# A change to a kernel

A Trainium2 kernel in raw Bass. Each change is traced through the code before it is run; then its result is given, and at the end why.

## The inputs

The reference program's inputs, by name, type and shape:

~~~text
x: float32 [16, 256, 256]
cond_1024: float32 [16, 256]
L0_cond_Wk: float32 [256, 768]
L0_cond_Wr: float32 [256, 768]
L0_ffn_Wg: float32 [8, 256]
L0_ffn_W1: float32 [8, 256, 1024]
L0_ffn_b1: float32 [8, 1024]
L0_ffn_W2: float32 [8, 1024, 256]
L0_ffn_b2: float32 [8, 256]
L1_cond_conv_b: float32 [256]
L1_cond_Wp: float32 [256, 128]
L1_cond_bp: float32 [128]
L1_cond_Ws: float32 [256, 64]
L1_cond_bs: float32 [64]
L1_cond_A_log: float32 [64]
L1_cond_dt_log: float32 [64]
L1_cond_Wo: float32 [64, 256]
L1_cond_bo: float32 [256]
L1_ffn_wqkv: float32 [2, 256, 1536]
L1_ffn_q_scale: float32 [2, 64]
L1_ffn_k_scale: float32 [2, 64]
L1_ffn_wo: float32 [2, 512, 256]
L1_ffn_ln_g: float32 [2, 256]
L1_ffn_ln_b: float32 [2, 256]
L1_ffn_w1: float32 [2, 256, 1364]
L1_ffn_b1: float32 [2, 1364]
L1_ffn_w2: float32 [2, 682, 256]
L1_ffn_b2: float32 [2, 256]
~~~

## The kernel

This version passes the check below. Parts that the changes do not touch are left out, as marked.

~~~python
import numpy as np
import concourse.bass as bass
from concourse import mybir
from concourse.alu_op_type import AluOpType as ALU
from contextlib import ExitStack
ACT = mybir.ActivationFunctionType
# ... lines 7 to 12 stand in the diff
L = 256
D = 256
T = B * L
P = 128
KD = D // P
def gated_recurrence(nc, ctx, mem, A):
    G = 3 * D
    W_SCALE = 256.0
    xt, hst = mem["xt"], mem["hst"]
    sb = lambda n, s, d: ctx.enter_context(nc.sbuf_tensor(n, s, d))
    pb = lambda n, s: ctx.enter_context(nc.psum_tensor(n, s, F32))
    sem = lambda n: ctx.enter_context(nc.semaphore(n))
    wk32 = sb("wk32", [P, KD, G], F32)
    wr32 = sb("wr32", [P, KD, G], F32)
    wk = [sb("wk_hi", [P, KD, G], F16), sb("wk_lo", [P, KD, G], F16)]
    wr = [sb("wr_hi", [P, KD, G], F16), sb("wr_lo", [P, KD, G], F16)]
    xs = [[sb(f"xs_{h}{p}", [P, KD, B], F16) for h in ("hi", "lo")] for p in range(2)]
    x_now = [sb(f"x_now{p}", [P, KD, B], F32) for p in range(2)]
    hh = [[sb(f"h_{h}{p}", [P, KD, B], F16) for h in ("hi", "lo")] for p in range(2)]
# ... lines 32 to 44 left out
    w_scaled, w_hi, w_split = sem("w_scaled"), sem("w_hi"), sem("w_split")
# ... lines 46 to 74 left out
    def _(pool):
        pool.memset(zero[:, :], 0.0).then_inc(zero_ready, 1)
        pool.wait_ge(zero_ready, 1)
        def split_x(i, t_off, first=False):
# ... lines 79 to 86 left out
            nc.gpsimd.tensor_tensor(xs[par][1][:, :, :], x_now[par][:, :, :], xs[par][0][:, :, :],
                                    ALU.subtract).then_inc(x_split, 1)
        def store_h(i, t):
            pool.wait_ge(h_full_ready, U * i + t + 1)
            nc.gpsimd.tensor_copy(hst[:, :, bass.ds(i * (U * B) + t * B, B)], hf[t % 2][:, :, :]).then_inc(h_stored, 1)
# ... lines 92 to 105 left out
    def _(pe):
# ... lines 107 to 128 left out
        pe.wait_ge(w_split, 2)
# ... lines 130 to 152 left out
    def _(dve):
        dve.wait_ge(w_loaded, 32)
        for n, (w, sc) in enumerate([(wr32, 0.25), (wk32, 0.5)]):
            nc.vector.tensor_scalar(w[:, :, 0:2 * D], w[:, :, 0:2 * D], sc * W_SCALE, None, ALU.mult).then_inc(w_scaled, 1)
            nc.vector.tensor_scalar(w[:, :, 2 * D:G], w[:, :, 2 * D:G], 2 * sc * W_SCALE, None, ALU.mult).then_inc(w_scaled, 1)
            dve.wait_ge(w_scaled, 2 * n + 2)
            wp = (wr, wk)[n]
            nc.vector.tensor_copy(wp[0][:, :, :], w[:, :, :]).then_inc(w_hi, 1)
            dve.wait_ge(w_hi, n + 1)
            nc.vector.tensor_tensor(wp[1][:, :, :], w[:, :, :], wp[0][:, :, :], ALU.subtract).then_inc(w_split, 1)
        dve.wait_ge(c_loaded, 16)
        nc.vector.tensor_scalar(cell[:, :, :], cnd[:, :, :], 2.0, None, ALU.mult).then_inc(cell_ready, 1)
# ... lines 165 to 167 left out
        nc.vector.tensor_tensor(hh[1][1][:, :, :], cell[:, :, :], hh[1][0][:, :, :], ALU.subtract).then_inc(h_split, 1)
        def step(i, t):
# ... lines 170 to 172 left out
            nc.vector.scalar_tensor_tensor(fresh[:, :, :], t_fg[:, 0:2, :], 1.0, t_fg[:, 2:4, :],
                                           ALU.subtract, ALU.mult).then_inc(kept, 1)
            dve.wait_ge(kept, t1)
            nc.vector.scalar_tensor_tensor(cell[:, :, :], keep[:, :, :], 0.5, fresh[:, :, :],
                                           ALU.mult, ALU.subtract).then_inc(cell_ready, 1)
            dve.wait_ge(tc_ready, t1)
            nc.vector.scalar_tensor_tensor(hh[par][0][:, :, :], t_o[:, :, :], 1.0, t_c[:, :, :],
                                           ALU.add, ALU.mult).then_inc(h_hi_ready, 1)
            dve.wait_ge(h_stored, t1)
            nc.vector.scalar_tensor_tensor(hf[par][:, :, :], t_o[:, :, :], 1.0, t_c[:, :, :],
                                           ALU.add, ALU.mult).then_inc(h_full_ready, 1)
            dve.wait_ge(h_full_ready, t1)
            nc.vector.tensor_tensor(hh[par][1][:, :, :], hf[par][:, :, :], hh[par][0][:, :, :],
                                    ALU.subtract).then_inc(h_split, 1)
        dve.sem_inc(h_stored, 2)
# ... lines 188 to 190 left out
E = 8
TOP = 2
HID = 1024
KH = HID // P
CAP = int(round(TOP * T * 1.05 / E))
CHUNK = 360
SUB = CHUNK // 3
CPE = -(-CAP // CHUNK)
STRIDE = CPE * CHUNK
NSLOTS = E * STRIDE
NT = T // P
TT = P // B
DROPPED = 4.0 * NSLOTS
def route(nc, ctx, mem, A):
    sb = lambda n, s, d=F32: ctx.enter_context(nc.sbuf_tensor(n, s, d))
    pb = lambda n, s: ctx.enter_context(nc.psum_tensor(n, s, F32))
    sem = lambda n: ctx.enter_context(nc.semaphore(n))
# ... lines 208 to 271 left out
    def _(dve):
# ... lines 273 to 277 left out
        V = nc.vector
# ... lines 279 to 282 left out
        V.tensor_tensor(dl[:, :, :], lg[:, :, :], over(m1[:, :]), ALU.subtract).then_inc(logit_sub, 1)
# ... lines 284 to 286 left out
        then(V.tensor_tensor(g[:, :, :], ex[:, :, :], over(rs[:, :]), ALU.mult))
        cur = g
        for k in range(TOP):
            then(V.tensor_reduce(gk[:, k, :], cur[:, :, :], AX.X, ALU.max))
            then(V.tensor_tensor(eq[:, :, :], cur[:, :, :], over(gk[:, k, :]), ALU.is_equal))
            then(V.scalar_tensor_tensor(cand[:, :, :], eq[:, :, :], -float(E), iota[:, :, :], ALU.mult, ALU.add))
# ... lines 293 to 296 left out
            if k == 0:
                then(V.scalar_tensor_tensor(rest[:, :, :], eq[:, :, :], -2.0, g[:, :, :], ALU.mult, ALU.add))
# ... lines 299 to 304 left out
        then(V.tensor_tensor_scan(flat(scan[:, :, :]), flat(keepcol[:, :, :]), flat(p_same[:, :, :]), 0.0, ALU.mult, ALU.add))
# ... lines 306 to 311 left out
        then(V.tensor_tensor(cv, cv, bv.unsqueeze(2).broadcast_to([P, E * TOP, NT]), ALU.add))
        then(V.tensor_tensor(cv, cv, hv, ALU.mult))
# ... lines 314 to 316 left out
        then(V.tensor_tensor(cw[:, :, :], gk[:, :, :], fits[:, :, :], ALU.mult))
        then(V.tensor_scalar(off[:, :, :], pos[:, :, :], float(CAP - 1), None, ALU.min))
        then(V.scalar_tensor_tensor(sl[:, :, :], idx[:, :, :], float(STRIDE), off[:, :, :], ALU.mult, ALU.add))
        then(V.tensor_scalar(miss[:, :, :], fits[:, :, :], -DROPPED, DROPPED, ALU.mult, ALU.add))
        then(V.tensor_tensor(miss[:, :, :], miss[:, :, :], sl[:, :, :], ALU.add))
        V.tensor_copy(get[:, :, :], sl[:, :, :]).then_inc(put_ready, 1)
        V.tensor_copy(put[:, :, :], miss[:, :, :]).then_inc(put_ready, 1)
    @blk.gpsimd
    def _(pool):
        pool.wait_ge(put_ready, 2)
        pool.wait_ge(rows_ready, NT)
        for n in range(NT):
            for k in range(TOP):
                nc.gpsimd.indirect_dma_start(slots, bass.IndirectOffsetOnAxis(put[:, k, n:n + 1], 0), rows[:, n, :], None,
                                             bounds_check=NSLOTS - 1, oob_is_err=False).then_inc(scattered, 16)
        pool.wait_ge(scattered, 16 * NT * TOP)
def experts(nc, ctx, mem, A):
    sb = lambda n, s, d=F32: ctx.enter_context(nc.sbuf_tensor(n, s, d))
# ... lines 335 to 380 stand in the diff
            pe.wait_ge(r_in[c % 3], 16 * ((CB // 3) * i + c // 3 + 1))
            for s in range(3):
                for k in range(KD):
                    last = nc.tensor.transpose(p_t[:, k, s * SUB:(s + 1) * SUB], rin[c % 3][:, s, k * P:(k + 1) * P], ident[0:SUB, 0:SUB])
# ... lines 385 to 456 stand in the diff
LP = L + PAD
def combine(nc, ctx, mem, A):
    sb = lambda n, s, d=F32: ctx.enter_context(nc.sbuf_tensor(n, s, d))
    sem = lambda n: ctx.enter_context(nc.semaphore(n))
    ident, ydram, x1, get, cw = mem["ident"], mem["ydram"], mem["x1"], mem["get"], mem["cw"]
    NB = 4
    yk = [[sb(f"yk{k}_{q}", [P, D]) for q in range(NB)] for k in range(TOP)]
    xr = [sb(f"xr{q}", [P, D]) for q in range(NB)]
    half = [sb(f"half{q}", [P, D]) for q in range(2)]
    whole = [sb(f"whole{q}", [P, D]) for q in range(2)]
    p_x = [ctx.enter_context(nc.psum_tensor(f"p_x{q}", [P, KD, P], F32)) for q in range(4)]
    gathered = [sem(f"gathered{q}") for q in range(NB)]
    x_rows = [sem(f"x_rows{q}") for q in range(NB)]
# ... lines 470 to 472 left out
    def _(pool):
        for k in range(KD):
            pool.memset(x1[:, k, :, 0:PAD], 0.0).then_inc(padded, 1)
        for n in range(NT):
            if n >= NB:
                pool.wait_ge(whole_ready, n - NB + 1)
            for k in range(TOP):
                nc.gpsimd.indirect_dma_start(yk[k][n % NB][:, :], None, ydram, bass.IndirectOffsetOnAxis(get[:, k, n:n + 1], 0),
# ... lines 481 to 488 left out
    def _(dve):
        for n in range(NT):
# ... lines 491 to 493 left out
            nc.vector.scalar_tensor_tensor(half[n % 2][:, :], yk[0][q][:, :], cw[:, 0, n:n + 1], xr[q][:, :],
                                           ALU.mult, ALU.add).then_inc(half_ready, 1)
# ... lines 496 to 498 left out
            nc.vector.scalar_tensor_tensor(whole[n % 2][:, :], yk[1][q][:, :], cw[:, 1, n:n + 1], half[n % 2][:, :],
                                           ALU.mult, ALU.add).then_inc(whole_ready, 1)
# ... lines 501 to 519 left out
PAIR = 2
# ... lines 521 to 523 left out
def state_scan(nc, ctx, mem, A):
    sb = lambda n, s, d=F32: ctx.enter_context(nc.sbuf_tensor(n, s, d))
    pb = lambda n, s: ctx.enter_context(nc.psum_tensor(n, s, F32))
    sem = lambda n: ctx.enter_context(nc.semaphore(n))
# ... lines 528 to 570 left out
    def _(act):
# ... lines 572 to 576 left out
        act.activation(sp_l[:, :], sp_e[:, :], ACT.Ln, bias=1.0).then_inc(sp_step, 1)
        act.wait_ge(bias_ready, 1)
        def body(i, q):
            n = 2 * i + q
            act.wait_ge(bc_sum, n + 1)
            act.wait_ge(yy_ready, n + 1)
            nc.scalar.activation(zz[q][:, :], p_bc[q][0:NS, :], ACT.Identity, bias=bias[0:NS, :]).then_inc(z_ready, 1)
            nc.scalar.activation(ct[q][:, :], p_bc[q][NS:P, :], ACT.Tanh, bias=bias[NS:P, :]).then_inc(ct_ready, 1)
            act.wait_ge(z_ready, n + 1)
            nc.scalar.activation(az[:, :], zz[q][:, :], ACT.Abs).then_inc(abs_ready, 1)
            act.wait_ge(abs_ready, n + 1)
            nc.scalar.activation(ez[:, :], az[:, :], ACT.Exp, scale=-1.0).then_inc(exp_ready, 1)
            act.wait_ge(exp_ready, n + 1)
            nc.scalar.activation(lz[q][:, :], ez[:, :], ACT.Ln, bias=1.0).then_inc(ln_ready, 1)
            act.wait_ge(u_sum, n + 1)
            nc.scalar.activation(uu[q][:, :], p_u[q][:, :], ACT.Identity, bias=bs[:, :]).then_inc(u_ready, 1)
        def out(i, q):
            n = 2 * i + q
            for m in range(KD):
                act.wait_ge(x2_sum, 2 * n + m + 2)
                nc.scalar.activation(x2[:, m, bass.ds(n * PAIR, PAIR), 1:LX], p_2[m][:, :, :],
                                     ACT.Identity, bias=bo[:, m:m + 1]).then_inc(x2_ready, 1)
# ... lines 599 to 603 left out
    def _(dve):
        V = nc.vector
        dve.wait_ge(loaded, 16 * LOADS)
        for k in range(TAPS):
            V.tensor_scalar(wpk[:, k, :], wp[:, 1, :], cnd[:, 1, k:k + 1], None, ALU.mult).then_inc(setup, 1)
# ... lines 609 to 614 left out
        V.tensor_scalar(prod[:, :], sp_v[:, 0:1], sp_v[:, 1:2], -1.0, ALU.mult, ALU.mult).then_inc(setup, 1)
# ... lines 616 to 618 left out
        V.tensor_scalar(decay[:, :], decay[:, :], prod[:, 0:1], None, ALU.mult).then_inc(setup, 1)
        dve.wait_ge(bias_sum, 1)
        V.tensor_tensor(bias[:, :], p_b[:, :], bp[:, :], ALU.add).then_inc(bias_ready, 1)
        def convolve(i, q):
            n = 2 * i + q
            for k in range(TAPS):
                a = acc[k % 2]
                if k < 2:
                    if k == 0:
                        V.tensor_scalar(a[0][:, :, :], tap(0, i * 2 + q, k), cnd[:, 0, k:k + 1], cb[:, 0:1], ALU.mult, ALU.add).then_inc(part, 1)
                    else:
                        V.tensor_scalar(a[0][:, :, :], tap(0, i * 2 + q, k), cnd[:, 0, k:k + 1], None, ALU.mult).then_inc(part, 1)
                else:
                    dve.wait_ge(part, TAPS * n + k - 1)
                    V.scalar_tensor_tensor(a[(k // 2) % 2][:, :, :], tap(0, i * 2 + q, k), cnd[:, 0, k:k + 1],
                                           a[1 - (k // 2) % 2][:, :, :], ALU.mult, ALU.add).then_inc(part, 1)
# ... lines 635 to 637 left out
        def step(i, q):
# ... lines 639 to 646 left out
            V.scalar_tensor_tensor(d1[:, :], bt[:, :], sp_v[:, 1:2], uu[q][:, :], ALU.mult, ALU.mult).then_inc(d_ready, 1)
# ... lines 648 to 655 left out
            V.tensor_tensor(yy[q][:, :], st[:, :], ct[q][:, :], ALU.mult).then_inc(yy_ready, 1)
        V.sem_inc(yy_ready, 2)
        V.sem_inc(x2_sum, 1)
# ... lines 659 to 669 left out
    def _(pe):
# ... lines 671 to 689 left out
        pe.sem_inc(x2_ready, 1)
# ... lines 691 to 700 left out
DEPTH = 2
HEADS = 8
DH = 64
INNER = HEADS * DH
WIN = 128
HC = INNER // P
FF = int(D * 4 * 2 / 3)
FK = -(-FF // P)
FSZ = [min(P, FF - c * P) for c in range(FK)]
WINS = L // WIN
NQ = PAIR * WINS
UNITS = PAIR * HEADS
# ... lines 713 to 715 left out
def transformer(nc, ctx, mem, A):
    sb = lambda n, s, d=F32: ctx.enter_context(nc.sbuf_tensor(n, s, d))
    sem = lambda n: ctx.enter_context(nc.semaphore(n))
    x2, ident = mem["x2"], mem["ident"]
    wqkv = sb("wqkv", [P, KD, 3 * INNER]); wo = sb("wo_a", [P, HC, D])
    w1 = sb("w1f", [P, KD, 2 * FF]); w2 = sb("w2f", [P, FK, D])
    b1 = sb("b1f", [P, DEPTH, 2 * FK]); b2 = sb("b2f", [P, DEPTH, KD]); lgb = sb("lgb", [P, DEPTH, 2, KD])
# ... lines 723 to 738 left out
    on = sb("on", [P, NQ, INNER]); oT = sb("oT", [P, HC, C2])
# ... lines 740 to 743 left out
    bank = [ctx.enter_context(nc.psum_tensor(f"bank{q}", [P, 512], F32)) for q in range(8)]
    O_BANKS = [[5, 6], [5, 2]]
    DOWN_BANKS = [7, 6]
    cst_in, cst_ready = sem("tr_cst_in"), sem("tr_cst_ready")
    wqkv_in, wo_in, w1_in, w2_in = sem("wqkv_in"), sem("wo_in"), sem("w1_in"), sem("w2_in")
# ... lines 749 to 755 left out
    s_done, sm_ready, probs_ready, pt_done, pt_out, pv_done = (sem(n) for n in ("s_done", "sm_ready", "probs_ready", "pt_done", "pt_out", "pv_done"))
    rinv_ready, on_ready, o_turned, oT_ready, wo_done, xmid_ready = (sem(n) for n in ("rinv_ready", "on_ready", "o_turned", "oT_ready", "wo_done", "xmid_ready"))
    mean_done, xc_ready, sqx_ready, var_done, lnv_ready, rstd_ready, xn_ready = (sem(n) for n in ("mean_done", "xc_ready", "sqx_ready", "var_done", "lnv_ready", "rstd_ready", "xn_ready"))
    g_done, a_done, g_ready, hh_ready, w2_done, x_done = (sem(n) for n in ("g_done", "a_done", "g_ready", "hh_ready", "w2_done", "x_done"))
    def wait(e, s, v):
        if not isinstance(v, int) or v > 0:
            e.wait_ge(s, v)
# ... lines 763 to 765 left out
    heads = lambda a: a.rearrange("p (h d) -> p h d", h=HEADS)
# ... lines 767 to 775 left out
    def _(sp):
# ... lines 777 to 780 left out
        def load_w1(l):
            sp.dma_start(w1[:, :, :], A["L1_ffn_w1"][l].rearrange("(k p) n -> p k n", p=P)).then_inc(w1_in, 16)
        def load_w2(l):
            full = (FK - 1) * P
            sp.dma_start(w2[:, 0:FK - 1, :], A["L1_ffn_w2"][l][0:full].rearrange("(k p) n -> p k n", p=P)).then_inc(w2_in, 16)
            sp.dma_start(w2[0:FF - full, FK - 1, :], A["L1_ffn_w2"][l][full:FF]).then_inc(w2_in, 16)
# ... lines 787 to 799 left out
        sp.wait_ge(a_done, FK * NP_)
        sp.wait_ge(g_done, FK * NP_)
# ... lines 802 to 805 left out
    def _(pool):
        pool.memset(mean_w[:, :], 1.0 / D).then_inc(cst_ready, 1)
        pool.memset(eps[:, :], 1e-5).then_inc(cst_ready, 1)
        def body(n, att, ffn):
            if att is None:
                return
            l, p = att
            wait(pool, qkv_done, 12 * n)
            if l:
                wait(pool, x_done, 2 * (n - NP_ + 1) + 1)
            for k in range(KD):
                last = nc.gpsimd.tensor_copy(hs[:, k, :, :], x2[:, k, bass.ds(p * PAIR, PAIR), :])
            last.then_inc(hs_ready, 1)
            for m in range(2 * NQ):
                pool.wait_ge(rot_ready, 8 * n + m + 1)
                t = qk[m // 2][m % 2]
                nc.gpsimd.tensor_tensor(t[:, :], t[:, :], rs[m % 2][:, :], ALU.add).then_inc(added, 1)
            pool.wait_ge(rn_ready, n + 1)
            for m in range(2 * NQ):
                pool.wait_ge(added, 8 * n + m + 1)
                t = qk[m // 2][m % 2]
                nc.gpsimd.tensor_tensor(heads(t[:, :]), heads(t[:, :]),
                                        rn[:, m // 2, m % 2, :].unsqueeze(2).broadcast_to([P, HEADS, DH]), ALU.mult).then_inc(normed, 1)
        turns(pool, body)
    @blk.tensor
    def _(pe):
        mm, tr = nc.tensor.matmul, nc.tensor.transpose
        def qkv_products(n):
            pe.wait_ge(hs_ready, n + 1)
            for m in range(3 * NQ):
                t, w = divmod(m, 3)
                if m < 5:
                    wait(pe, *[(xmid_ready, 2 * n), (xmid_ready, 2 * n), (on_ready, 4 * n), (xc_ready, 2 * n), (lnv_ready, n)][m])
# ... lines 839 to 849 left out
        def ffn_up(f):
            pe.wait_ge(xn_ready, 2 * f + 2)
            for c in range(FK):
                for half in (1, 0):
                    if half:
                        if c == 0:
                            pe.wait_ge(on_ready, 4 * f + 4)
                        elif c == 1:
                            pe.wait_ge(x_done, 2 * f + 1)
                        else:
                            pe.wait_ge(g_ready, FK * f + c - 1)
                    else:
                        if c == 0:
                            pe.wait_ge(x_done, 2 * f + 1)
                        else:
                            pe.wait_ge(hh_ready, FK * f + c + 1)
# ... lines 866 to 870 left out
        def ffn_down(f, m, c0, c1, attends=True):
            if c0 == 0:
                pe.wait_ge(hh_ready, FK * f + FK + 1)
                if m == 1:
                    pe.wait_ge(on_ready, 4 * f + 4 + 2) if attends else wait(pe, g_ready, FK * f + FK)
            for c in range(c0, c1):
                last = mm(bank[DOWN_BANKS[m]][:, :], w2[0:FSZ[c], c, m * P:(m + 1) * P], hh[0:FSZ[c], c, :], start=(c == 0), stop=(c == FK - 1))
            if c1 == FK:
                last.then_inc(w2_done, 1)
# ... lines 880 to 889 left out
        def scores(n, u):
            s, h = divmod(u, HEADS)
            if u >= 2:
                pe.wait_ge(sm_ready, UNITS * n + u - 1)
            r = slice(DH * (h % 2), DH * (h % 2) + DH)
            q, k = qkT[0][r, h // 2, :], qkT[1][r, h // 2, :]
            b = s * L
            mm(bank[u % 2][:, 0:WIN], q[:, b:b + WIN], k[:, b:b + WIN], start=True, stop=True)
            mm(bank[u % 2][:, WIN:SC], q[:, b + WIN:b + L], k[:, b:b + L], start=True, stop=True).then_inc(s_done, 1)
        def turn_probs(n, u):
            pe.wait_ge(probs_ready, UNITS * n + u + 1)
            if u >= 2:
                pe.wait_ge(pt_out, UNITS * n + u - 1)
            for c in range(3):
                last = tr(bank[3 + u % 2][:, c * P:(c + 1) * P], pr[u % 3][:, c * P:(c + 1) * P], ident[:, :])
            last.then_inc(pt_done, 1)
        def values(n, u):
            s, h = divmod(u, HEADS)
            pe.wait_ge(pt_out, UNITS * n + u + 1)
            if u == 0:
                wait(pe, g_ready, FK * n)
            if u == HEADS:
                pe.wait_ge(on_ready, 4 * n + 1)
            hd = slice(h * DH, (h + 1) * DH)
            t = pT[u % 2]
            mm(bank[O_BANKS[s][0]][:, hd], t[:, 0, :], vv[2 * s][:, hd], start=True, stop=True)
            mm(bank[O_BANKS[s][1]][:, hd], t[:, 1, :], vv[2 * s][:, hd], start=True, stop=False)
            mm(bank[O_BANKS[s][1]][:, hd], t[:, 2, :], vv[2 * s + 1][:, hd], start=False, stop=True).then_inc(pv_done, 1)
        def turn_o(n, q):
            pe.wait_ge(on_ready, 4 * n + q + 1)
            if q < 2:
                pe.wait_ge(pt_out, UNITS * n + UNITS)
            else:
                pe.wait_ge(oT_ready, 4 * n + q - 1)
            for c in range(HC):
                last = tr(bank[3 + q % 2][:, c * P:(c + 1) * P], on[:, q, c * P:(c + 1) * P], ident[:, :])
            last.then_inc(o_turned, 1)
        def project(n):
            pe.wait_ge(oT_ready, 4 * n + 4)
            pe.wait_ge(sm_ready, UNITS * n + UNITS)
            for m in range(KD):
                for c in range(HC):
                    last = mm(bank[m][:, :], wo[:, c, m * P:(m + 1) * P], oT[:, c, :], start=(c == 0), stop=(c == HC - 1))
                last.then_inc(wo_done, 1)
        def mean(n, p):
            pe.wait_ge(xmid_ready, 2 * n + 2)
            for k in range(KD):
                last = mm(pair(bank[3][:, :]), mean_w[:, :], x_mid(k, p, k), start=(k == 0), stop=(k == KD - 1))
            last.then_inc(mean_done, 1)
        def variance(n):
            pe.wait_ge(sqx_ready, n + 1)
# ... lines 941 to 947 stand in the diff
                if isinstance(n, int):
                    pe.wait_ge(wqkv_in, 16 * (att[0] + 1))
                qkv_products(n)
            if ffn is not None:
                ffn_up(f)
            if att is not None:
                turn_qk(n)
                pe.wait_ge(qkT_ready, 8 * n + 8)
# ... lines 956 to 964 stand in the diff
                        values(n, b - 3)
                turn_o(n, 0)
                turn_o(n, 1)
            elif ffn is not None:
                ffn_down(f, 0, 0, FK, False)
            if att is not None:
                turn_o(n, 2)
                turn_o(n, 3)
# ... lines 973 to 984 stand in the diff
                pe.wait_ge(w1_in, 16 * (att[0] + 1))
                pe.wait_ge(w2_in, 32 * (att[0] + 1))
                if n:
                    pe.wait_ge(x_done, 2 * f + 2)
                for j in range(2 * FK):
                    half, c = divmod(j, FK)
                    o = half * FF + c * P
                    for k in range(KD):
                        last = mm(bank[7][0:FSZ[c], j:j + 1], w1[:, k, o:o + FSZ[c]], lgb[:, att[0], 1, k:k + 1], start=(k == 0), stop=(k == KD - 1))
                last.then_inc(b1_sum, 1)
        pe.wait_ge(cst_ready, 2)
        pe.wait_ge(cst_in, 96)
        pe.sem_inc(w2_done, 1)
        turns(pe, body)
    @blk.scalar
    def _(act):
        S = nc.scalar.activation
        def body(n, att, ffn):
            f = n - 1
            if att is not None:
                wait(act, pv_done, UNITS * n)
                for t in range(NQ):
                    for w in range(2):
                        m = 2 * t + w
                        act.wait_ge(qkv_done, 12 * n + 3 * t + w + 1)
                        wait(act, ss_ready, 8 * n + m - 1)
                        S(sq[m % 2][:, :], bank[QB(3 * t + w)][:, :], ACT.Square).then_inc(sq_ready, 1)
                    act.wait_ge(qkv_done, 12 * n + 3 * t + 3)
                    S(vv[t][:, :], bank[QB(3 * t + 2)][:, :], ACT.Copy).then_inc(v_ready, 1)
                act.wait_ge(ss_ready, 8 * n + 8)
                S(nrm[:, :, :, :], ss[:, :, :, :], ACT.Sqrt).then_inc(nrm_ready, 1)
            if ffn is not None:
                act.wait_ge(b1_ready, ffn[0] + 1)
                for c in range(FK):
                    act.wait_ge(g_done, FK * f + c + 1)
                    act.wait_ge(hh_ready, FK * f + max(c - 1, 0) + 1)
                    S(gg[c % 2][0:FSZ[c], :], bank[5 + c % 2][0:FSZ[c], :], ACT.Gelu, bias=b1e[0:FSZ[c], FK + c:FK + c + 1]).then_inc(g_ready, 1)
            if att is None:
                return
            wait(act, s_done, UNITS * n)
            for m in range(2 * NQ):
                act.wait_ge(qk_turned, 8 * n + m + 1)
                S(qkT[m % 2][:, :, (m // 2) * WIN:(m // 2 + 1) * WIN], bank[1 + m % 4][:, :].rearrange("p (c t) -> p c t", c=HC),
                  ACT.Copy).then_inc(qkT_ready, 1)
            wait(act, on_ready, 4 * n)
            for u in range(UNITS):
                act.wait_ge(sm_ready, UNITS * n + u + 1)
                wait(act, pt_done, UNITS * n + u - 2)
                r = u % 3
                S(pr[r][:, 0:WIN], sm[r][:, 0:WIN], ACT.Exp, scale=-1.0, bias=mx[:, r, 0:1], accum_out=rsum[:, 0, u:u + 1])
                S(pr[r][:, WIN:SC], sm[r][:, WIN:SC], ACT.Exp, scale=-1.0, bias=mx[:, r, 1:2], accum_out=rsum[:, 1, u:u + 1]).then_inc(probs_ready, 1)
            wait(act, wo_done, 2 * n)
            for q in range(NQ):
                act.wait_ge(o_turned, 4 * n + q + 1)
                S(oT[:, :, q * WIN:(q + 1) * WIN], bank[3 + q % 2][:, :].rearrange("p (c t) -> p c t", c=HC), ACT.Copy).then_inc(oT_ready, 1)
            act.wait_ge(xc_ready, 2 * n + 2)
            wait(act, var_done, n)
            S(sqx[:, :, :], xc[:, :, :], ACT.Square).then_inc(sqx_ready, 1)
            act.wait_ge(var_done, n + 1)
            S(lnv[:, :], bank[4][:, :], ACT.Ln, bias=eps[:, :]).then_inc(lnv_ready, 1)
            act.wait_ge(lnv_ready, n + 1)
            wait(act, xn_ready, 2 * n)
            S(rstd[:, :], lnv[:, :], ACT.Exp, scale=-0.5).then_inc(rstd_ready, 1)
# ... lines 1048 to 1050 left out
    def _(dve):
        V = nc.vector
        def tables(l):
            H = DH // 2
            for w in range(2):
                ql = lambda a, b: qks[:, l, w, a:b].unsqueeze(1).broadcast_to([P, WINS, b - a])
                V.tensor_tensor(tab[:, w, 0, :, :], tabs[:, w, 0, :, :], ql(0, DH), ALU.mult)
                V.tensor_tensor(tab[:, w, 1, :, 0:H], tabs[:, w, 1, :, 0:H], ql(H, DH), ALU.mult)
                last = V.tensor_tensor(tab[:, w, 1, :, H:DH], tabs[:, w, 1, :, H:DH], ql(0, H), ALU.mult)
            last.then_inc(tab_ready, 1)
            dve.wait_ge(tab_ready, l + 1)
        def rotate(n, m):
            t, w = divmod(m, 2)
            win = t % WINS
            H = DH // 2
            src = heads(bank[QB(3 * t + w)][:, :])
            dve.wait_ge(sq_ready, 8 * n + m + 1)
            c = lambda a, b, i: tab[:, w, i, win, a:b].unsqueeze(1).broadcast_to([P, HEADS, b - a])
            V.tensor_tensor(heads(qk[t][w][:, :]), src, c(0, DH, 0), ALU.mult)
            wait(dve, added, 8 * n + m - 1)
            o = heads(rs[m % 2][:, :])
            V.tensor_tensor(o[:, :, 0:H], src[:, :, H:DH], c(0, H, 1), ALU.mult)
            V.tensor_tensor(o[:, :, H:DH], src[:, :, 0:H], c(H, DH, 1), ALU.mult).then_inc(rot_ready, 1)
            V.tensor_reduce(ss[:, t, w, :], heads(sq[m % 2][:, :]), AX.X, ALU.add).then_inc(ss_ready, 1)
        def norms(n):
# ... lines 1076 to 1079 left out
            wait(dve, normed, 8 * n)
            V.reciprocal(fl(rn[:, :, :, :]), fl(nrm[:, :, :, :])).then_inc(rinvn_ready, 1)
            dve.wait_ge(rinvn_ready, n + 1)
            V.tensor_scalar(rn[:, :, 0, :], rn[:, :, 0, :], QK_SCALE, None, ALU.mult).then_inc(rn_ready, 1)
        def gate(f, c):
            dve.wait_ge(g_ready, FK * f + c + 1)
            dve.wait_ge(a_done, FK * f + c + 1)
            V.scalar_tensor_tensor(hh[0:FSZ[c], c, :], bank[7][0:FSZ[c], :], b1e[0:FSZ[c], c:c + 1], gg[c % 2][0:FSZ[c], :],
                                   ALU.add, ALU.mult).then_inc(hh_ready, 1)
        def mask_scores(n, u):
            dve.wait_ge(s_done, UNITS * n + u + 1)
            wait(dve, probs_ready, UNITS * n + u - 2)
            dve.sem_inc(s_seen, 1)
            r = u % 3
            for w, (a, b) in enumerate(((0, WIN), (WIN, SC))):
                last = V.tensor_tensor_reduce(out=sm[r][:, a:b], in0=bank[u % 2][:, a:b], in1=mask[:, a:b], scale=-1.0, scalar=3e38,
                                              op0=ALU.add, op1=ALU.min, accum_out=mx[:, r, w:w + 1])
            last.then_inc(sm_ready, 1)
        def probs_out(n, u):
# ... lines 1099 to 1114 stand in the diff
                V.tensor_tensor(x_mid(m, p), pair(bank[m][:, :]), x_mid(m, p), ALU.add).then_inc(xmid_ready, 1)
        def centre(n, p):
            dve.wait_ge(mean_done, n + 1)
            dve.wait_ge(xmid_ready, 2 * n + 2)
            for k in range(KD):
                V.tensor_tensor(pair(xc[:, k, :]), x_mid(k, p, k), pair(bank[3][:, :]), ALU.subtract).then_inc(xc_ready, 1)
        def scale(n, l):
            dve.wait_ge(rstd_ready, n + 1)
            wait(dve, a_done, FK * n)
            for k in range(KD):
                V.scalar_tensor_tensor(xn[:, k, :], xc[:, k, :], lgb[:, l, 0, k:k + 1], rstd[:, :], ALU.mult, ALU.mult).then_inc(xn_ready, 1)
        def finish(f, l, p, m):
            dve.wait_ge(w2_done, 2 * f + m + 2)
            V.scalar_tensor_tensor(x_mid(m, p), pair(bank[DOWN_BANKS[m]][:, :]), b2[:, l, m:m + 1], x_mid(m, p), ALU.add, ALU.add).then_inc(x_done, 1)
        def body(n, att, ffn):
            f = n - 1
            if att is not None:
                if isinstance(n, int):
                    tables(att[0])
                wait(dve, qk_turned, 8 * n)
                for m in range(2 * NQ):
                    rotate(n, m)
                norms(n)
            if ffn is not None:
                dve.wait_ge(w2_done, 2 * f + 1)
                for c in range(FK):
# ... lines 1141 to 1153 stand in the diff
                residual(n, att[1])
                centre(n, att[1])
                scale(n, att[0])
            if ffn is not None:
                finish(f, ffn[0], ffn[1], 1)
            if att is not None and isinstance(n, int):
                dve.wait_ge(b1_sum, att[0] + 1)
                V.tensor_tensor(b1e[:, 0:FK - 1], bank[7][:, 0:FK - 1], b1[:, att[0], 0:FK - 1], ALU.add)
                V.tensor_tensor(b1e[:, FK:2 * FK - 1], bank[7][:, FK:2 * FK - 1], b1[:, att[0], FK:2 * FK - 1], ALU.add)
                z = FSZ[-1]
                V.tensor_tensor(b1e[0:z, FK - 1:2 * FK:FK], bank[7][0:z, FK - 1:2 * FK:FK], b1[0:z, att[0], FK - 1:2 * FK:FK],
                                ALU.add).then_inc(b1_ready, 1)
                dve.wait_ge(b1_ready, att[0] + 1)
        dve.wait_ge(cst_in, 96)
        for s in (x_done, hh_ready):
            dve.sem_inc(s, 1)
        turns(dve, body)
def finish_output(nc, ctx, mem, A):
    sem = lambda n: ctx.enter_context(nc.semaphore(n))
# ... lines 1173 to 1236 left out
def shape_constants():
# ... lines 1238 to 1250 left out
    own, before = np.where(j <= i, 0, NEVER), np.where(j >= i, 0, NEVER)
# ... lines 1252 to 1259 left out
    return {
        "rot_tabs": tabs, "mask": mask, "ident": np.eye(P, dtype=f), "route_masks": routes.transpose(1, 0, 2),
        "iota": np.broadcast_to(np.tile(np.arange(E, dtype=f), NT), (P, NT * E)),
        "keepcol": np.broadcast_to(keepcol.ravel(), (P, E * TOP * NT)),
    }
def layouts(x, cond_1024, L0_ffn_Wg, L0_ffn_b1, L1_cond_conv_b, L1_cond_bp, L1_cond_bs, L1_cond_A_log, L1_cond_dt_log, L1_cond_bo,
            L1_ffn_q_scale, L1_ffn_k_scale, L1_ffn_ln_g, L1_ffn_ln_b, L1_ffn_b1, L1_ffn_b2, **whole):
    cols = lambda a: a.reshape(KD, P).T
    b1 = np.zeros((DEPTH, 2, FK * P), np.float32)
# ... lines 1269 to 1284 left out
    arrays, A = {}, {}
    for name, a in given.items():
        arrays[f"in_{name}"] = np.ascontiguousarray(a)
        A[name] = nc.dram_tensor(f"in_{name}", a.shape, mybir.dt.from_np(a.dtype), kind="ExternalInput").ap()
# ... lines 1289 to 1293 left out
~~~

## The check

Each version is built for the chip and then run in the instruction-level simulator with its race detector on. The run must end, and the outputs must be finite and agree with the reference within bounds. A version can fail by a data race, a semaphore race, a deadlock, NaN or inf, wrong values, a read of memory that it has not written, or a refusal by the build. The simulator fills memory that was never written with NaN and refuses most reads of bytes that still belong to an earlier tile. The race detector takes semaphore waits and drains, with what follows from them, as order. Queue order serves between TensorE's matmuls and transposes, except in the row-tile case below; on another engine it does not order a compute instruction's write after an earlier compute instruction's read, whatever the distance. It also counts as data races, when nothing orders them, two engines on one PSUM bank and 32-partition quadrant, reads included; two matmuls from different row tiles of one tiling mode into one bank and quadrant; and two Pool instructions in which different Q7 cores both read or both write the same 16 partitions, the cores being counted from each operand's start partition. A wait on an engine's compute instruction covers its earlier compute instructions. Most reads of SBUF or PSUM bytes last written under another tensor's name are refused, padding included.

## Change 1, to the kernel above

~~~diff
--- before.py
+++ after.py
@@ -7,6 +7,7 @@
 AX = mybir.AxisListType
 F32 = mybir.dt.float32
 F16 = mybir.dt.float16
+F32R = mybir.dt.float32r
 U32 = mybir.dt.uint32
 I32 = mybir.dt.int32
 B = 16
@@ -335,46 +336,54 @@
     pb = lambda n, s: ctx.enter_context(nc.psum_tensor(n, s, F32))
     sem = lambda n: ctx.enter_context(nc.semaphore(n))
     ident, slots, ydram = mem["ident"], mem["slots"], mem["ydram"]
-    w1 = [sb(f"w1_{q}", [P, KD, HID]) for q in range(2)]
-    w2 = [sb(f"w2_{q}", [P, KH, D]) for q in range(2)]
+    w1_raw, w2_raw = sb("w1_raw", [P, KD, HID]), sb("w2_raw", [P, KH, D])
+    w1 = [[sb(f"w1_{h}{q}", [P, KD, HID], F32R) for h in ("hi", "lo")] for q in range(2)]
+    w2 = [[sb(f"w2_{h}{q}", [P, KH, D], F32R) for h in ("hi", "lo")] for q in range(2)]
     b1 = [sb(f"b1_{q}", [P, KH]) for q in range(2)]
     b2 = [sb(f"b2_{q}", [P, D]) for q in range(2)]
     rin = [sb(f"rin{q}", [SUB, 3, D]) for q in range(3)]
-    xin = sb("xin", [P, KD, CHUNK])
-    hid = sb("hid", [P, KH, CHUNK])
+    xin = [[sb(f"xin_{h}{q}", [P, KD, CHUNK], F32R) for h in ("hi", "lo")] for q in range(2)]
+    gelu = [sb(f"gelu{q}", [P, CHUNK]) for q in range(3)]
+    hid = [[sb(f"hid_{h}{q}", [P, KH, CHUNK], F32R) for h in ("hi", "lo")] for q in range(2)]
     yout = [sb(f"yout{q}", [SUB, 3, D]) for q in range(2)]
     p_t = pb("p_t", [P, KD, 512])
     p_h = [pb(f"p_h{q}", [P, CHUNK]) for q in range(3)]
     p_y = [pb(f"p_y{q}", [SUB, D]) for q in range(3)]
-    w_in = [sem(f"w_in{q}") for q in range(2)]
+    w_in, b_in, w_hi, w_split = [sem("w1_in"), sem("w2_in")], [sem(f"b_in{q}") for q in range(2)], sem("w_hi"), sem("w_split")
     r_in = [sem(f"r_in{q}") for q in range(3)]
-    turned, xin_ready, h_sum, h_ready, y_sum, y_ready = (sem(n) for n in ("turned", "xin_ready", "h_sum", "h_ready", "y_sum", "y_ready"))
+    turned, xin_hi, xin_ready, h_sum, gelu_ready, h_hi, h_ready, y_sum, y_ready = (
+        sem(n) for n in ("turned", "xin_hi", "xin_ready", "h_sum", "gelu_ready", "hid_hi", "h_ready", "y_sum", "y_ready"))
     y_stored = [sem(f"y_stored{q}") for q in range(2)]
     CB = 2 * CPE
     NI = E // 2
     blk = ctx.enter_context(nc.Block())
     sv = slots.rearrange("(a s p) d -> a p s d", p=SUB, s=3)
     yv = ydram.rearrange("(a s p) d -> a p s d", p=SUB, s=3)
+    HALVES = ((0, 0), (0, 1), (1, 0))
     @blk.sync
     def _(sp):
         sp.sem_inc(turned, CB)
+        sp.sem_inc(w_split, 2)
         def weights(i, q):
+            e = i * 2 + q
+            sp.wait_ge(w_split, 2 * e + 2)
+            sp.dma_start(w1_raw[:, :, :], A["L0_ffn_W1"].rearrange("e (k p) n -> e p k n", p=P)[bass.ds(e, 1)].rearrange("o p k n -> (o p) k n")).then_inc(w_in[0], 16)
+            sp.dma_start(w2_raw[:, :, :], A["L0_ffn_W2"].rearrange("e (k p) n -> e p k n", p=P)[bass.ds(e, 1)].rearrange("o p k n -> (o p) k n")).then_inc(w_in[1], 16)
+        def biases(i, q):
+            e = i * 2 + q
             sp.wait_ge(y_ready, 3 * CB * i + 3 * CPE * (q + 1))
-            e = i * 2 + q
-            sp.dma_start(w1[q][:, :, :], A["L0_ffn_W1"].rearrange("e (k p) n -> e p k n", p=P)[bass.ds(e, 1)].rearrange("o p k n -> (o p) k n")).then_inc(w_in[q], 16)
-            sp.dma_start(w2[q][:, :, :], A["L0_ffn_W2"].rearrange("e (k p) n -> e p k n", p=P)[bass.ds(e, 1)].rearrange("o p k n -> (o p) k n")).then_inc(w_in[q], 16)
-            sp.dma_start(b1[q][:, :], A["b1T"][:, bass.ds(e * KH, KH)]).then_inc(w_in[q], 16)
-            sp.dma_start(b2[q][:, :], A["L0_ffn_b2"][bass.ds(e, 1), :].broadcast_to([P, D])).then_inc(w_in[q], 16)
+            sp.dma_start(b1[q][:, :], A["b1T"][:, bass.ds(e * KH, KH)]).then_inc(b_in[q], 16)
+            sp.dma_start(b2[q][:, :], A["L0_ffn_b2"][bass.ds(e, 1), :].broadcast_to([P, D])).then_inc(b_in[q], 16)
         def slot_rows(i, c):
             sp.wait_ge(turned, CB + CB * i + c - 2)
             sp.dma_start(rin[c % 3][:, :, :], sv[bass.ds(i * CB + c, 1)].rearrange("o p s d -> (o p) s d")).then_inc(r_in[c % 3], 16)
-        def body(i):
+        with sp.Fori(0, NI) as i:
             for q in range(2):
                 weights(i, q)
                 for c in range(CPE):
                     slot_rows(i, q * CPE + c)
-        with sp.Fori(0, NI) as i:
-            body(i)
+                    if c == 0:
+                        biases(i, q)
     @blk.tensor
     def _(pe):
         def turn(i, c):
@@ -385,72 +394,126 @@
             last.then_inc(turned, 1)
         def up(i, c):
             q = c // CPE
-            pe.wait_ge(w_in[q], 64 * i + 64)
+            if c % CPE == 0:
+                pe.wait_ge(w_split, 2 * (2 * i + q) + 3)
             pe.wait_ge(xin_ready, CB * i + c + 1)
             for j in range(KH):
-                pe.wait_ge(h_ready, KH * (CB * i + c) + j + 1)
+                pe.wait_ge(gelu_ready, KH * (CB * i + c) + j + 1)
+                out = p_h[(c * KH + j) % 3][:, :]
                 for k in range(KD):
-                    last = nc.tensor.matmul(p_h[(c * KH + j) % 3][:, :], w1[q][:, k, j * P:(j + 1) * P], xin[:, k, :],
-                                            start=(k == 0), stop=(k == KD - 1))
+                    for a, b in HALVES:
+                        last = nc.tensor.matmul(out, w1[q][a][:, k, j * P:(j + 1) * P], xin[c % 2][b][:, k, :],
+                                                start=(k == 0 and a + b == 0), stop=(k == KD - 1 and a == 1))
                 last.then_inc(h_sum, 1)
         def down(i, c):
             q = c // CPE
+            if c % CPE == 0:
+                pe.wait_ge(w_split, 2 * (2 * i + q) + 4)
             pe.wait_ge(h_ready, KH * (CB * i + c + 1) + 3)
             for s in range(3):
                 pe.wait_ge(y_ready, 3 * (CB * i + c) + s + 3 * CB - 2)
                 for j in range(KH):
-                    last = nc.tensor.matmul(p_y[s][:, :], hid[:, j, s * SUB:(s + 1) * SUB], w2[q][:, j, :],
-                                            start=(j == 0), stop=(j == KH - 1))
+                    for a, b in HALVES:
+                        last = nc.tensor.matmul(p_y[s][:, :], hid[c % 2][a][:, j, s * SUB:(s + 1) * SUB], w2[q][b][:, j, :],
+                                                start=(j == 0 and a + b == 0), stop=(j == KH - 1 and a == 1))
                 last.then_inc(y_sum, 1)
-        def body(i, tail=False):
+        def body(i, first=False, tail=False):
             for c in range(CB):
                 up(i, c)
                 if not (tail and c == CB - 1):
                     turn(i, c + 1)
-                down(i, c)
+                if c:
+                    down(i, c - 1)
+                elif not first:
+                    down(i - 1, CB - 1)
         turn(0, 0)
-        with pe.Fori(0, NI - 1) as i:
+        body(0, first=True)
+        with pe.Fori(1, NI - 1) as i:
             body(i)
-        body(NI - 1, True)
+        body(NI - 1, tail=True)
+        down(NI - 1, CB - 1)
     @blk.scalar
     def _(act):
+        act.sem_inc(gelu_ready, 3)
         act.sem_inc(h_ready, 3)
         with act.Fori(0, NI) as i:
             for c in range(CB):
+                if c % CPE == 0:
+                    act.wait_ge(b_in[c // CPE], 32 * i + 32)
                 for j in range(KH):
-                    act.wait_ge(h_sum, KH * (CB * i + c) + j + 1)
-                    nc.scalar.activation(hid[:, j, :], p_h[(c * KH + j) % 3][:, :], ACT.Gelu,
-                                         bias=b1[c // CPE][:, j:j + 1]).then_inc(h_ready, 1)
+                    u = c * KH + j
+                    act.wait_ge(h_sum, KH * CB * i + u + 1)
+                    act.wait_ge(h_ready, KH * CB * i + u + 1)
+                    nc.scalar.activation(gelu[u % 3][:, :], p_h[u % 3][:, :], ACT.Gelu,
+                                         bias=b1[c // CPE][:, j:j + 1]).then_inc(gelu_ready, 1)
     @blk.vector
     def _(dve):
         dve.sem_inc(y_ready, 3 * CB)
         def take(i, c):
+            hi, lo = xin[c % 2]
             dve.wait_ge(turned, CB * i + CB + c + 1)
-            for k in range(KD):
-                last = nc.vector.tensor_copy(xin[:, k, :], p_t[:, k, 0:CHUNK])
-            last.then_inc(xin_ready, 1)
+            nc.vector.tensor_copy(hi[:, :, :], p_t[:, :, 0:CHUNK]).then_inc(xin_hi, 1)
+            dve.wait_ge(xin_hi, CB * i + c + 1)
+            nc.vector.tensor_tensor(lo[:, :, :], p_t[:, :, 0:CHUNK], hi[:, :, :].bitcast(F32), ALU.subtract).then_inc(xin_ready, 1)
+        def weights_hi(i, q):
+            e = i * 2 + q
+            for n, (raw, (hi, lo)) in enumerate(((w1_raw, w1[q]), (w2_raw, w2[q]))):
+                dve.wait_ge(w_in[n], 16 * e + 16)
+                nc.vector.tensor_copy(hi[:, :, :], raw[:, :, :]).then_inc(w_hi, 1)
+        def split_hidden(i, c):
+            hi, lo = hid[c % 2]
+            for j in range(KH):
+                u = c * KH + j
+                dve.wait_ge(gelu_ready, KH * CB * i + u + 4)
+                nc.vector.tensor_copy(hi[:, j, :], gelu[u % 3][:, :]).then_inc(h_hi, 1)
+                dve.wait_ge(h_hi, KH * CB * i + u + 1)
+                nc.vector.tensor_tensor(lo[:, j, :], gelu[u % 3][:, :], hi[:, j, :].bitcast(F32), ALU.subtract).then_inc(h_ready, 1)
         def bias(i, c):
             if not (isinstance(i, int) and i == 0 and c < 2):
                 dve.wait_ge(y_stored[c % 2], 16 * (CB // 2 * i + c // 2))
             for s in range(3):
                 dve.wait_ge(y_sum, 3 * (CB * i + c) + s + 1)
                 nc.vector.tensor_tensor(yout[c % 2][:, s, :], p_y[s][:, :], b2[c // CPE][0:SUB, :], ALU.add).then_inc(y_ready, 1)
-        def body(i, tail=False):
+        def body(i, first=False, tail=False):
             for c in range(CB):
+                split_hidden(i, c)
                 if not (tail and c == CB - 1):
                     take(i, c + 1)
-                bias(i, c)
+                if c:
+                    bias(i, c - 1)
+                elif not first:
+                    bias(i - 1, CB - 1)
+                if c == 0:
+                    weights_hi(i, 1)
+                elif c == CPE and not tail:
+                    weights_hi(i + 1, 0)
         take(0, 0)
-        body(0)
+        weights_hi(0, 0)
+        body(0, first=True)
         with dve.Fori(1, NI - 1) as i:
             body(i)
-        body(NI - 1, True)
+        body(NI - 1, tail=True)
+        bias(NI - 1, CB - 1)
     @blk.gpsimd
     def _(pool):
-        with pool.Fori(0, NI) as i:
-            for c in range(CB):
+        def weights_lo(i, q):
+            e = i * 2 + q
+            for n, (raw, (hi, lo)) in enumerate(((w1_raw, w1[q]), (w2_raw, w2[q]))):
+                pool.wait_ge(w_hi, 2 * e + n + 1)
+                pool.tensor_tensor(lo[:, :, :], raw[:, :, :], hi[:, :, :].bitcast(F32), ALU.subtract).then_inc(w_split, 1)
+        def store(i, q):
+            for c in range(q * CPE, (q + 1) * CPE):
                 pool.wait_ge(y_ready, 3 * (CB * i + c + 1) + 3 * CB)
                 pool.dma_start(yv[bass.ds(i * CB + c, 1)].rearrange("o p s d -> (o p) s d"), yout[c % 2][:, :, :]).then_inc(y_stored[c % 2], 16)
+        weights_lo(0, 0)
+        with pool.Fori(0, NI - 1) as i:
+            weights_lo(i, 1)
+            store(i, 0)
+            weights_lo(i + 1, 0)
+            store(i, 1)
+        weights_lo(NI - 1, 1)
+        store(NI - 1, 0)
+        store(NI - 1, 1)
         for q in range(2):
             pool.wait_ge(y_stored[q], 16 * (CB // 2) * NI)
 PAD = 15
@@ -941,7 +1004,7 @@
             for k in range(KD):
                 last = mm(bank[4][:, :], mean_w[:, :], sqx[:, k, :], start=(k == 0), stop=(k == KD - 1))
             last.then_inc(var_done, 1)
-        FILL = [0, 1, 2, 3, 7, 11]
+        FILL = [[0, 2, 4, 6, 8, 11], [13, 16, 18]]
         def body(n, att, ffn):
             f = n - 1
             if att is not None:
@@ -956,9 +1019,11 @@
                 for b in range(UNITS + 3):
                     if b < UNITS:
                         scores(n, b)
-                    if ffn is not None and b in FILL:
-                        c = FILL.index(b)
-                        ffn_down(f, 0, c, c + 1)
+                    if ffn is not None:
+                        for m in range(KD):
+                            if b in FILL[m]:
+                                c = FILL[m].index(b)
+                                ffn_down(f, m, c, c + 1)
                     if 2 <= b < UNITS + 2:
                         turn_probs(n, b - 2)
                     if b >= 3:
@@ -973,12 +1038,10 @@
                 if isinstance(n, int):
                     pe.wait_ge(wo_in, 16 * (att[0] + 1))
                 project(n)
-            if ffn is not None:
-                ffn_down(f, 1, 0, FK // 2, att is not None)
             if att is not None:
                 mean(n, att[1])
             if ffn is not None:
-                ffn_down(f, 1, FK // 2, FK, att is not None)
+                ffn_down(f, 1, len(FILL[1]) if att is not None else 0, FK, att is not None)
             if att is not None:
                 variance(n)
             if att is not None and isinstance(n, int):
@@ -1099,16 +1162,16 @@
             dve.wait_ge(pt_done, UNITS * n + u + 1)
             wait(dve, pv_done, UNITS * n + u - 1)
             V.tensor_copy(pT[u % 2][:, :, :], bank[3 + u % 2][:, 0:SC].rearrange("p (c t) -> p c t", c=3)).then_inc(pt_out, 1)
-        def normalise(n, s):
+        def normalise(n, s, w):
             us = slice(s * HEADS, (s + 1) * HEADS)
-            dve.wait_ge(pv_done, UNITS * n + (s + 1) * HEADS)
-            if s == 0:
-                wait(dve, o_turned, 4 * n)
-            V.reciprocal(rinv[:, :, us], rsum[:, :, us]).then_inc(rinv_ready, 1)
-            dve.wait_ge(rinv_ready, 2 * n + s + 1)
-            for w in range(WINS):
-                V.tensor_tensor(heads(on[:, 2 * s + w, :]), heads(bank[O_BANKS[s][w]][:, :]),
-                                rinv[:, w, us].unsqueeze(2).broadcast_to([P, HEADS, DH]), ALU.mult).then_inc(on_ready, 1)
+            if w == 0:
+                dve.wait_ge(pv_done, UNITS * n + (s + 1) * HEADS)
+                if s == 0:
+                    wait(dve, o_turned, 4 * n)
+                V.reciprocal(rinv[:, :, us], rsum[:, :, us]).then_inc(rinv_ready, 1)
+                dve.wait_ge(rinv_ready, 2 * n + s + 1)
+            V.tensor_tensor(heads(on[:, 2 * s + w, :]), heads(bank[O_BANKS[s][w]][:, :]),
+                            rinv[:, w, us].unsqueeze(2).broadcast_to([P, HEADS, DH]), ALU.mult).then_inc(on_ready, 1)
         def residual(n, p):
             for m in range(KD):
                 dve.wait_ge(wo_done, 2 * n + m + 1)
@@ -1141,13 +1204,16 @@
                     gate(f, c)
             if att is not None:
                 for b in range(UNITS + 2):
+                    if b == HEADS + 3:
+                        normalise(n, 0, 0)
                     if b < UNITS:
                         mask_scores(n, b)
                     if b >= 2:
                         probs_out(n, b - 2)
                     if b == HEADS + 3:
-                        normalise(n, 0)
-                normalise(n, 1)
+                        normalise(n, 0, 1)
+                for w in range(WINS):
+                    normalise(n, 1, w)
             if ffn is not None:
                 finish(f, ffn[0], ffn[1], 0)
             if att is not None:
~~~

### Trace

1. Hunks in order.
   - `F32R` is added.
   - `experts` gets raw staging `w1_raw`, `w2_raw`; hi/lo pairs for `w1`, `w2`, `xin`, `hid`; `gelu` x3; and semaphores `w_in` (w1_in, w2_in), `b_in`, `w_hi`, `w_split`, `xin_hi`, `gelu_ready`, `h_hi`.
   - SP splits weights from biases.
   - PE issues three products per pair and runs `down` one chunk late.
   - ACT writes `gelu`. DVE splits hidden, input and weight-hi. Pool makes weight-lo and stores.
   - In `transformer`, `FILL` becomes two lists, the bank 6 down products move into the attention loop, and `normalise` is cut per window.

2. Constants: CAP=1075, CPE=3, CB=6, NI=4, KH=8, KD=2. Let g=6i+c and let u be the global hidden index. PSUM is unchanged: 2+3+3 banks.
   SBUF bytes: raw 16384, weights 65536, b 2112, rin 9216, xin 11520, gelu 4320, hid 46080, yout 6144, in all 161312. About 208 KiB (212992) is usable. `ident`, `get` and `cw` are small. Which of `x1` and `hst` is live here stands in omitted lines, so no total can be formed.

3. Operands. Both matmul operands are F32R, with moving widths 360 and 256, within 512. DVE or Pool writes every F32R buffer with dtype F32R. Subtractions read `hi...bitcast(F32)`, and the DVE one has at most one PSUM input. Pool touches SBUF only, every operand starting at partition 0, so cores keep their own partitions.

4. Accumulation flags. `HALVES` runs (0,0),(0,1),(1,0). `start` holds only at k=0 (0,0) and `stop` only at the last k with a=1, which is the final product. This gives hi·hi + hi·lo + lo·hi; the missing lo·lo is tiny. Each group has its own bank.

5. Weight ring: can raw be overwritten early? `w_split` starts at 2. For e=0 the DMA waits for 2; e=1 waits for 4, meaning both Pool subtractions of e=0 finished, each after `w_hi` and hence after the DVE copy. e=7 waits for 16=2+14. PE `up` waits for 2e+3 and `down` for 2e+4: 3 and 4 for e=0, 17 and 18 for e=7. Pool's first increment follows DVE's wait on an SP load issued after SP's `sem_inc`, so no increment is unordered.

6. Is w1[q]/w2[q] overwritten while read? `weights_hi(i,1)` follows `bias(i-1,5)`, whose y_sum waits cover the last down of that expert. `weights_hi(i+1,0)` at c=3 follows `bias(i,2)`. Pool's earlier read of hi reached PE through `w_split`, then DVE through y_sum. Both engines are covered.

7. gelu and p_h. ACT u waits h_ready≥u+1; the split of u-3 leaves 3+(u-2)=u+1. PE waits gelu_ready≥u+1, left by gelu u-3. The split waits u+4=3+u+1. ACT's two initial incs precede all DVE incs on `h_ready` by way of gelu_ready≥4. Counts agree.

8. hid[g%2]: the previous reader is down(g-2). DVE did bias(g-2) in the preceding turn, after y_sum. This also orders DVE's own earlier read of hi, which queue order alone would not. xin[g%2]: take(g) follows split(g-1), so gelu_ready implies up(g-2) is complete. That `up` had waited `xin_ready` from the lo subtraction. p_t: turn(g+1) follows up(g), which waited xin_ready≥g+1, so both DVE reads are finished.

9. p_y: down waits 3g+s+16; the bias of g-1 leaves 18+3(g-1)+s+1, the same number. down waits h_ready≥8(g+1)+3, all of chunk g. yout: bias(g) waits for the store of g-2, with thresholds 16·(3i+c//2); bias(0,5) run as i=1 needs 32, the stores of chunks 1 and 3.

10. Biases. `biases` waits 18i+9(q+1). For i=1, q=0 that is 27, nine biases after the initial 18, so chunk 2 is finished and b1[0], b2[0] are free. ACT waits b_in≥32i+32, both DMAs. DVE reads b2 with no wait of its own, yet y_sum follows down, h_ready and gelu_ready, hence ACT's wait. Closed.

11. Deadlock, first trip. SP: weights 0, rows 0, biases 0 (9≤18), rows 1 and 2, weights 1 (needs w_split 4). DVE: take(0), weights_hi(0,0). PE up(0) needs 3, then turn(1). DVE: split(0), take(1), weights_hi(0,1). Pool makes that lo before store(0,0), and bias(0,2) needs only store 0. The first trip runs.

12. Middle trip. Pool store(i,0) needs bias 2, made at DVE c=3 just before weights_hi(i+1,0). That needs SP weights(i+1,0), past rows(i,5) (turn(i,2)) and past biases(i,1), which needs bias(i-1,5) from c=0. Biases 3 and 4 need stores 1 and 2, which precede Pool's next lo. bias(i,5) needs store 3, after weights_lo(i+1,0), already enabled at c=3. PE up(i,3) needs weights_hi(i,1), after down(i-1,5) at PE c=0. No cycle.

13. Last trip: the tail skips turn and take 24 and weights_hi(4,0). Pool makes eight lo pairs and drains 16·3·4. The final down and bias match.

14. Rows: rin[g%3] waits turned≥g+4=6+(g-2). turn(0,6) waits r_in[0]≥48, the third load (g=0,3,6). Exact.

15. Transformer fills. FF=682, FK=6. m=0 places six chunks at b=0..11; m=1 places three at 13,16,18 and the rest 3..5 after `mean`. b reaches 18. Is bank 6 still held by attention? s=0 uses banks 5 and 6, s=1 uses 5 and 2. `pe.wait_ge(on_ready, 4 * f + 4 + 2)` is 4n+2, the inc of `normalise(n, 0, 1)`, which reads bank 6. Project uses 0 and 1, mean 3, turns 3 and 4. Bank 6 is clear.

16. Could b=13 block? DVE b=11 `normalise(n,0,0)` needs pv_done 16n+8, values(7) at PE b=10. PE values(8) needs on_ready 4n+1. DVE then masks 11, does probs_out(9) (turn_probs(9) precedes values(8) on PE), then window 1. Nothing needs PE b=13. w2_done comes for m=0 first, as `finish` expects. With att None, m=1 runs 0..6 with both waits.

17. The removed `ffn_down` half held waits only at c0==0, and these now fire at b=13. rinv rewrites stay behind the `o_turned` wait, kept under w==0, s==0.

18. Names: `sem("w_hi")`, `sem("w_split")` repeat the recurrence's, and "w1_in", "w2_in" the transformer's. Each stage takes semaphores through a passed `ctx`; its closing lines are left out and the Trainium skill does not say how names are treated.

19. Weighing: no fault follows from the printed lines. The riskiest new access is bank 6 at b=13, closed by the `on_ready` wait of 4n+2; next is the weight-hi overwrite, closed by `bias` before it. Residual doubt is space and repeated names. The forecast is a pass.

Verdict before the run: it passes the check (chance of passing: 80 in 100).

### Result

The version passed the check.

## Why change 1 passed

A near version failed with a semaphore race:

~~~text
SemaphoreRace: DVE (I-5441) waits for semaphore $139 w_in >= 16, which can be met by SP (I-2316) (incremented it to 16) and also by SP (I-2317) (incremented it to 32): on hardware the wait may pass after either.
~~~

From that version to this one:

~~~diff
--- before.py
+++ after.py
@@ -350,5 +350,5 @@
     p_h = [pb(f"p_h{q}", [P, CHUNK]) for q in range(3)]
     p_y = [pb(f"p_y{q}", [SUB, D]) for q in range(3)]
-    w_in, b_in, w_hi, w_split = sem("w_in"), sem("b_in"), sem("w_hi"), sem("w_split")
+    w_in, b_in, w_hi, w_split = [sem("w1_in"), sem("w2_in")], [sem(f"b_in{q}") for q in range(2)], sem("w_hi"), sem("w_split")
     r_in = [sem(f"r_in{q}") for q in range(3)]
     turned, xin_hi, xin_ready, h_sum, gelu_ready, h_hi, h_ready, y_sum, y_ready = (
@@ -368,11 +368,11 @@
             e = i * 2 + q
             sp.wait_ge(w_split, 2 * e + 2)
-            sp.dma_start(w1_raw[:, :, :], A["L0_ffn_W1"].rearrange("e (k p) n -> e p k n", p=P)[bass.ds(e, 1)].rearrange("o p k n -> (o p) k n")).then_inc(w_in, 16)
-            sp.dma_start(w2_raw[:, :, :], A["L0_ffn_W2"].rearrange("e (k p) n -> e p k n", p=P)[bass.ds(e, 1)].rearrange("o p k n -> (o p) k n")).then_inc(w_in, 16)
+            sp.dma_start(w1_raw[:, :, :], A["L0_ffn_W1"].rearrange("e (k p) n -> e p k n", p=P)[bass.ds(e, 1)].rearrange("o p k n -> (o p) k n")).then_inc(w_in[0], 16)
+            sp.dma_start(w2_raw[:, :, :], A["L0_ffn_W2"].rearrange("e (k p) n -> e p k n", p=P)[bass.ds(e, 1)].rearrange("o p k n -> (o p) k n")).then_inc(w_in[1], 16)
         def biases(i, q):
             e = i * 2 + q
             sp.wait_ge(y_ready, 3 * CB * i + 3 * CPE * (q + 1))
-            sp.dma_start(b1[q][:, :], A["b1T"][:, bass.ds(e * KH, KH)]).then_inc(b_in, 16)
-            sp.dma_start(b2[q][:, :], A["L0_ffn_b2"][bass.ds(e, 1), :].broadcast_to([P, D])).then_inc(b_in, 16)
+            sp.dma_start(b1[q][:, :], A["b1T"][:, bass.ds(e * KH, KH)]).then_inc(b_in[q], 16)
+            sp.dma_start(b2[q][:, :], A["L0_ffn_b2"][bass.ds(e, 1), :].broadcast_to([P, D])).then_inc(b_in[q], 16)
         def slot_rows(i, c):
             sp.wait_ge(turned, CB + CB * i + c - 2)
@@ -440,5 +440,5 @@
             for c in range(CB):
                 if c % CPE == 0:
-                    act.wait_ge(b_in, 32 * (2 * i + c // CPE) + 32)
+                    act.wait_ge(b_in[c // CPE], 32 * i + 32)
                 for j in range(KH):
                     u = c * KH + j
@@ -459,5 +459,5 @@
             e = i * 2 + q
             for n, (raw, (hi, lo)) in enumerate(((w1_raw, w1[q]), (w2_raw, w2[q]))):
-                dve.wait_ge(w_in, 32 * e + 16 * n + 16)
+                dve.wait_ge(w_in[n], 16 * e + 16)
                 nc.vector.tensor_copy(hi[:, :, :], raw[:, :, :]).then_inc(w_hi, 1)
         def split_hidden(i, c):
~~~

The easiest place to break was the pair of loads in `weights`. Both go out behind one `sp.wait_ge(w_split, 2 * e + 2)`, so both can be in flight together. This version gives each its own semaphore: `w_in[0]` for `w1_raw` and `w_in[1]` for `w2_raw`. DVE then waits with `dve.wait_ge(w_in[n], 16 * e + 16)`. The next increment of either semaphore needs `w_split` at 2e+4. That follows both Pool subtractions of expert e, which follow DVE's copies and their waits. Each threshold therefore has one load that can meet it.

The near version sent both loads to one `w_in` and waited for `32 * e + 16 * n + 16`. For e=0, n=0 that is 16, and the message says I-2316 or I-2317 can meet it. DVE could then have copied `w1_raw` before its load had landed. The rule comes from the message. The Trainium skill's DMA page says the same of two DMAs sharing a semaphore: partial completions of one can fill the count for the other.

Splitting `b_in` by `q` removes a like doubt. The two experts' bias loads in i=0 wait for `y_ready` at 9 and 18, and both are met by the initial 18. That part of the near version was not run to a message. Here ACT's 32 is the whole sum of one pair.

On a chip. No chip run of this version is shown, and a pass in the simulator leaves that open.

The trace in hindsight. The outcome was reached with the deciding count missing. Step 5 counted `w_split` and mentioned "DVE's wait on an SP load", but no step counted `w_in[n]` or asked why it is two semaphores. Step 10 noted that ACT waits for both bias DMAs, without the reason for the split by `q`. Step 16 is false in "Nothing needs PE b=13": DVE's `probs_out(n, 11)` needs `turn_probs(n, 11)`, which PE issues there. What holds is that `normalise(n, 0, 1)` comes earlier on DVE and does not need it. Step 2's space total and step 18's doubt over repeated semaphore names rested on left-out lines or unknown builder behaviour. The pass settles both for this build.

To carry over. When weight loads are restaged and waited for one at a time, check that no wait for a partial count sits on a semaphore shared by DMAs in flight together. Either give each its own semaphore or wait for the full sum.
